# A change to a kernel

A Trainium2 kernel in raw Bass. Each change is traced through the code before it is run; then its result is given, and at the end why.

## The inputs

The reference program's inputs, by name, type and shape:

~~~text
L0_attn_a_x: float32 [8, 256, 128]
L0_attn_a_Mq: float32 [128, 512]
L0_attn_a_Mk: float32 [128, 512]
L0_attn_a_Mv: float32 [128, 128]
L0_attn_b_wq: float32 [128, 128]
L0_attn_b_w_down: float32 [128, 64]
L0_attn_b_wk_up: float32 [64, 128]
L0_attn_b_wv_up: float32 [64, 128]
L0_attn_b_wo: float32 [128, 128]
L0_ffn_w_gate: float32 [128, 8]
L0_ffn_b_gate: float32 [8]
L0_ffn_W1: float32 [8, 128, 512]
L0_ffn_b1: float32 [8, 512]
L0_ffn_W2: float32 [8, 512, 128]
L0_ffn_b2: float32 [8, 128]
~~~

## The kernel

This version passes the check below. Parts that the changes do not touch are left out, as marked.

~~~python
from contextlib import ExitStack
import numpy as np
import concourse.bass as bass
from concourse import mybir
ALU = mybir.AluOpType
ACT = mybir.ActivationFunctionType
AX = mybir.AxisListType
F32 = mybir.dt.float32
BF16 = mybir.dt.bfloat16
I32 = mybir.dt.int32
U32 = mybir.dt.uint32
P = 128
D = 128
B = 8
T = 256
NT = B * T // P
EPS = 1e-5
HA = 8
KA = 64
VA = D // HA
RT = T // HA
# ... lines 22 to 48 left out
def build(nc, x_in, Mq_in, Mk_in, Mv_in, wq_in, wdown_in, wkup_in, wvup_in, wo_in,
          wg_in, bg_in, W1_in, b1_in, W2_in, b2_in, cst_in, sel_in, out, xs_dram):
    with ExitStack() as ctx:
        def sb(name, shape, dt=F32):
            return ctx.enter_context(nc.sbuf_tensor(name, shape, dt))
        def sem(name):
            return ctx.enter_context(nc.semaphore(name))
        x = sb("x", [P, NT, D])
        xnb = sb("xnb", [P, 2, 2, D])
        xnT = sb("xnT", [D, NT + 2, P])
        xnTb = sb("xnTb", [D, 2, 2, P])
        cst = sb("cst", [P, NCST])
        def const(name):
            a, b = CST[name]
            return cst[:, a:b]
        ident = const("ident")
        stat = sb("stat", [P, 2, 2, 6])
        mv = sb("mv", [P, 2, 2, 2])
        rstd = sb("rstd", [P, 2, 2])
        consts = sb("consts", [P, 2, 2])
        Mq = sb("Mq", [D, HA * KA])
        Mk = sb("Mk", [D, HA * KA])
        Mv = sb("Mv", [D, HA * VA])
        xb = sb("xb", [D, 2, T])
        QT = sb("QT", [P, 2, HA, P])
        keys = sb("keys", [P, 2 * 2 * 4 * HA * RT])
        KH = keys[:, 0:2 * 4 * HA * RT].rearrange("p (a s j i) -> p a s j i", a=2, s=4, i=RT)
        Va = sb("Va", [P, 2, 2, HA * VA])
        E = sb("E", [P, 4, 2, 2, T])
        nmax = sb("nmax", [P, 4, 4])
        den = sb("den", [P, 4, 4])
        rden = sb("rden", [P, 4, 4])
        vs = sb("vs", [P, 4, 2, 2, HA * VA])
        OT = sb("OT", [P, 2, 2, 4, RT])
        W1 = sb("W1", [D, NE, MLP])
        W2 = sb("W2", [P, NE, MC, D])
        b1 = sb("b1", [P, NE, MLP])
        b2 = sb("b2", [P, NE, D])
        wg = sb("wg", [D, NE])
        bg = sb("bg", [P, NE])
        zeros = sb("zeros", [P, D])
        lg = sb("lg", [P, 2, NE])
        lmax = sb("lmax", [P, 2])
        lsub = sb("lsub", [P, NT, NE])
        lexp = sb("lexp", [P, NT, NE])
        route_p = sb("route_p", [P, 2, NT])
        cand = sb("cand", [P, 2, NE])
        cmax = sb("cmax", [P, 2])
        onehot = sb("onehot", [P, 2, NE])
        pair = sb("pair", [P, NE])
        sofar = sb("sofar", [P, NE])
        above = sb("above", [P, NE, NT])
        tiles = sb("tiles", [P, 4, NE])
        place = sb("place", [P, 2, NE])
        mine = sb("mine", [P, 2, NE])
        pos_f = sb("pos_f", [P, 2])
        pos = sb("pos", [P, NT], U32)
        posb = sb("posb", [P, 2, 2], U32)
        past = sb("past", [P, SLOTS, NE])
        expert_f = sb("expert_f", [P, SLOTS])
# ... lines 109 to 114 left out
        xgT = sb("xgT", [D, 2, P])
        hb = sb("hb", [P, 2, MLP])
        hT = sb("hT", [P, 2, MC, P])
        yo = sb("yo", [P, 2, D])
        yg = sb("yg", [P, NT, D])
        sel = sb("sel", [P, HB, P], BF16)
        identb = sb("identb", [P, P], BF16)
        wq = sb("wq", [D, HB * DB])
        wdown = sb("wdown", [D, LAT])
        wkv = sb("wkv", [LAT, 2 * D])
        wo = sb("wo", [D, D])
        latT = sb("latT", [LAT, T])
        turn = sb("turn", [P, 2, 2, 2, D])
        rest = sb("rest", [P, 2, 2, D])
        rest2 = sb("rest2", [P, 2, 2, D])
        qs = sb("qs", [P, 2, 2, HB, 64], BF16)
        ks = sb("ks", [P, 2, 2, HB, 64], BF16)
        vst = sb("vst", [P, 2, 2, D])
        Vb = sb("Vb", [P, 2, 2, HB, 32])
        nm = sb("nm", [P, 2, HB])
        nmr = sb("nmr", [P, 2, HB])
        ms = sb("ms", [P, 2, P], BF16)
        mT = sb("mT", [P, 2, P], BF16)
        rsum = sb("rsum", [P, 2, HB])
        OTb = vs[:, :, :, :, :].rearrange("p s h c n -> p (s h c n)").rearrange(
            "p (a q t) -> p a q t", a=2, t=T)
        spare = OT[:, :, :, :, :].rearrange("p h j s i -> p (h j s i)").rearrange("p (k u c) -> p k u c", k=2, u=2)
        att, attT = spare[:, 0, :, :], spare[:, 1, :, :]
        qT = QT[:, :, :, :].rearrange("p a j t -> p (a j t)").bitcast(BF16).rearrange(
            "p (a n t) -> p a n t", a=2, t=T)
        kT = keys[:, :].bitcast(BF16).rearrange("p (a n h t) -> p a n h t", a=2, h=2, t=T)
        Eb = E[:, :, :, :, :].rearrange("p s h c q -> p (s h c q)")[:, 0:2 * 3 * 512].rearrange(
            "p (a k c) -> p a k c", a=2, c=512)
        pb = [ctx.enter_context(nc.psum_tensor(f"bank{i}", [P, 512], F32)) for i in range(4)]
        S4 = ctx.enter_context(nc.psum_tensor("S4", [P, 4, 512], F32))
        S = [S4[:, 0:2, :], S4[:, 2:4, :]]
        loaded = sem("loaded")
        x_loaded = [sem(f"x_loaded{g}") for g in range(4)]
        stored = sem("stored")
        norm = []
        for n in range(4):
            norm.append({k: sem(f"n{n}_{k}") for k in
                         ("stats", "go", "mv", "vareps", "rstd", "xn", "xt", "xnT")})
        a_xb = sem("a_xb")
        a_proj = sem("a_proj")
        a_evd = sem("a_evd")
        a_eva = sem("a_eva")
        a_scores = sem("a_scores")
        a_max = sem("a_max")
        a_exp = sem("a_exp")
        a_rden = sem("a_rden")
        a_vs = sem("a_vs")
        a_av = sem("a_av")
        a_ot = sem("a_ot")
        a_f = sem("a_f")
        a_x = sem("a_x")
        ffn = []
        for n in range(2):
            ffn.append({k: sem(f"f{n}_{k}") for k in
                        ("logits", "chain", "chain1", "chain2", "exp", "counts", "rank", "totals", "pos", "go",
# ... lines 175 to 195 left out
        def own(n, c):
            return n == 3 or (n == 1 and isinstance(c, int) and c >= B - 2)
# ... lines 198 to 201 left out
        def waits(eng, s, value):
            if not isinstance(value, int) or value > 0:
                eng.wait_ge(s, value)
        def live(tile):
            return not isinstance(tile, int) or 0 <= tile < SLOTS
        def there(b):
            return not isinstance(b, int) or 0 <= b < B
# ... lines 209 to 216 left out
        def router_at(b, point):
            return {(5, 0): 1, (6, 0): 2, (7, 0): 3, (7, 1): 4, (7, 2): 5, (7, 3): 6, (8, 0): 7}.get(
                (b, point) if isinstance(b, int) else None)
# ... lines 220 to 253 left out
        def _(sp):
# ... lines 255 to 275 left out
            def ffn_loads(n):
                f = ffn[n]
# ... lines 278 to 292 left out
            for c in range(B):
                sp.wait_ge(ffn[1]["x"], 2 * c + 2)
                sp.dma_start(out_view[:, 2 * c:2 * c + 2, :], x[:, 2 * c:2 * c + 2, :]).then_inc(stored, 16)
            sp.wait_ge(stored, 16 * B)
        def evacuate_a(eng, p, i, bank):
            copy = eng.tensor_copy if eng.engine == mybir.EngineType.DVE else eng.copy
            j0 = 4 * bank
            if i == 0:
                src = pb[bank][:, :].rearrange("p (j t) -> p j t", j=4)
# ... lines 302 to 304 left out
            if i == 1:
                src = pb[bank][:, :].rearrange("p (j s i) -> p j s i", j=4, s=4)
                return copy(KH[:, p, :, j0:j0 + 4, :].rearrange("p s j i -> p j s i"), src)
            src = pb[bank][:, 0:HA * 32].rearrange("p (j c d) -> p j c d", j=HA, c=2)
# ... lines 309 to 311 left out
        def _(dve):
            def norm_stats(n, c, p):
                s = norm[n]
# ... lines 315 to 321 left out
            def norm_apply(n, c, p):
                s = norm[n]
                dve.wait_ge(s["rstd"], c + 1)
                if own(n, c):
                    if n == 1:
                        dve.wait_ge(copied, len(copies))
                elif isinstance(c, int) and c < 2:
                    if n > 0:
                        dve.wait_ge(norm[n - 1]["xt"], B)
                        if n == 2:
                            dve.wait_ge(ffn[0][f"scat{p}"], 16 * (NT // 2 - 2))
                else:
                    dve.wait_ge(s["xt"], c - 1)
                    if n % 2:
                        dve.wait_ge(ffn[n // 2][f"scat{p}"], (c - p) * 16)
                for u in range(2):
                    last = dve.tensor_scalar(normed(n, c, p)[:, u, :], x[:, bass.ds(c * 2 + u, 1), :].squeeze(1),
                                             mv[:, p, u, 0:1], rstd[:, p, u:u + 1], ALU.subtract, ALU.mult)
                last.then_inc(s["xn"], 1)
            def route_logits(n, c, p, bank):
                f = ffn[n]
                chain = Chain(dve, f["chain1"])
                chain.restart(c * 7)
                dve.wait_ge(f["logits"], c + 1)
                chain.link(dve.tensor_tensor(lg[:, :, :], bank[:, 0:2 * NE].rearrange("p (t e) -> p t e", e=NE),
                                             bg[:, :].unsqueeze(1).to_broadcast([P, 2, NE]), ALU.add))
                chain.link(dve.tensor_reduce(lmax[:, :], lg[:, :, :], AX.X, ALU.max))
                lmb = lmax[:, :].unsqueeze(2).to_broadcast([P, 2, NE])
                chain.inc(dve.tensor_tensor(lsub[:, bass.ds(c * 2, 2), :], lg[:, :, :], lmb, ALU.subtract))
                chain.link(dve.tensor_tensor(cand[:, :, :], lg[:, :, :], lmb, ALU.is_equal))
                chain.link(dve.tensor_tensor(cand[:, :, :], cand[:, :, :],
                                             const("order").unsqueeze(1).to_broadcast([P, 2, NE]), ALU.mult))
                chain.link(dve.tensor_reduce(cmax[:, :], cand[:, :, :], AX.X, ALU.max))
                chain.link(dve.tensor_tensor(onehot[:, :, :], cand[:, :, :],
                                             cmax[:, :].unsqueeze(2).to_broadcast([P, 2, NE]), ALU.is_equal))
                assert chain.k == 7
                dve.tensor_tensor(pair[:, :], onehot[:, 0, :], onehot[:, 1, :], ALU.add).then_inc(f["counts"], 1)
            def route_places(n, c, p, bank):
                f = ffn[n]
# ... lines 361 to 363 left out
                chain.link(dve.tensor_tensor(place[:, 0, :], bank[:, 2 * NE:3 * NE], const("region"), ALU.add))
# ... lines 365 to 367 left out
                last = dve.tensor_copy(pos[:, bass.ds(c * 2, 2)], pos_f[:, :])
                if not own(2 * n + 1, c):
                    last = dve.tensor_copy(posb[:, p, :], pos_f[:, :])
                last.then_inc(f["pos"], 1)
                chain.link(dve.tensor_tensor(sofar[:, :], sofar[:, :], pair[:, :], ALU.add))
                assert chain.k == 5
            def router_first(n, h):
                if there(h - 2): route_logits(n, h - 2, h % 2, pb[3])
            def router_second(n, h):
                if there(h - 2): route_places(n, h - 2, h % 2, pb[3])
            def a_norm(c):
                if there(c): norm_apply(0, c, c % 2)
                if there(c + 1):
                    dve.wait_ge(x_loaded[(c + 1) // 2], 16)
                    norm_stats(0, c + 1, (c + 1) % 2)
            dve.wait_ge(pool_const, 3)
            a_norm(-1)
            dve.wait_ge(x_loaded[0], 16)
            norm_stats(0, 1, 1)
            norm_apply(0, 0, 0)
            dve.wait_ge(x_loaded[1], 16)
            norm_stats(0, 2, 0)
            norm_apply(0, 1, 1)
            def a_evacuate(b, p, i):
                dve.wait_ge(a_proj, b * 5 + 2 * i + 1)
                evacuate_a(dve, p, i, 0).then_inc(a_evd, 1)
            def a_step(b, hp, p, lag, nxt):
                g = b * 4 + hp
                dve.wait_ge(a_scores, g + 1)
                dve.tensor_reduce(nmax[:, hp, :], S4[:, 2 * (hp % 2):2 * (hp % 2) + 2, :]
                                  .rearrange("p h (c q) -> p h c q", c=2), AX.X, ALU.max,
                                  negate=True).then_inc(a_max, 1)
                if nxt and hp < 3:
# ... lines 401 to 408 stand in the diff
                    if 4 * b + hp + 3 < B:
                        dve.wait_ge(x_loaded[(4 * b + hp + 3) // 2], 16)
# ... lines 411 to 425 stand in the diff
            def a_outT(g, q):
                dve.wait_ge(a_av, g + 1)
                dve.tensor_copy(OT[:, :, :, q, :], pb[2][:, 0:128].rearrange("p (h j i) -> p h j i", h=2, j=2)
                                ).then_inc(a_ot, 1)
            def a_add(b, bank=pb[3]):
                dve.wait_ge(a_f, b + 1)
                xs = x[:, bass.ds(b * 2, 2), :]
                dve.tensor_tensor(xs, xs, bank[:, 0:256].rearrange("p (h c) -> p h c", h=2), ALU.add
                                  ).then_inc(a_x, 1)
            for i in range(3):
                a_evacuate(0, 0, i)
            for b in range(3):
                if b == 2:
                    dve.wait_ge(b_loaded, 112)
                for hp in range(4):
                    a_step(b, hp, b % 2, b > 0, True)
            dve.wait_ge(w_loaded, 64)
            with dve.Fori(0, 2) as h:
                for hp in range(4):
                    a_step(h * 2 + 3, hp, 1, True, True)
                for hp in range(4):
                    a_step(h * 2 + 4, hp, 0, True, True)
            for hp in range(4):
# ... lines 449 to 461 stand in the diff
                f = ffn[n]
                chain = Chain(dve, f["chain"])
                link = chain.link
                dve.wait_ge(f["totals"], 1)
                link(dve.tensor_tensor(above[:, :, :], pb[3][:, 3 * NE:4 * NE].unsqueeze(2).to_broadcast([P, NE, NT]),
                                       const("steps").unsqueeze(1).to_broadcast([P, NE, NT]), ALU.is_gt))
                link(dve.tensor_reduce(tiles[:, 0, :], above[:, :, :], AX.X, ALU.add))
                link(dve.tensor_tensor_scan(tiles[:, 1, :], const("ones")[:, 0:NE], tiles[:, 0, :], 0.0,
                                            ALU.mult, ALU.add))
                chain.inc(dve.tensor_tensor(past[:, :, :],
                                            const("slots").unsqueeze(2).to_broadcast([P, SLOTS, NE]),
                                            tiles[:, 1, :].unsqueeze(1).to_broadcast([P, SLOTS, NE]), ALU.is_ge))
                link(dve.tensor_scalar(skip[:, :], tiles[:, 0, :], -float(P), float(REGION), ALU.mult, ALU.add))
                chain.inc(dve.tensor_reduce(expert_f[:, :], past[:, :, :], AX.X, ALU.add))
                link(dve.tensor_tensor(skipped[:, :, 0:NE - 1], past[:, :, 0:NE - 1],
                                       skip[:, 0:NE - 1].unsqueeze(1).to_broadcast([P, SLOTS, NE - 1]), ALU.mult))
                chain.inc(dve.tensor_scalar(expert[:, :], expert_f[:, :], float(NE - 1), None, ALU.min))
                link(dve.tensor_reduce(row_f[:, :], skipped[:, :, 0:NE - 1], AX.X, ALU.add))
                dve.scalar_tensor_tensor(out=row[:, :], in0=const("slots"), scalar=float(P), in1=row_f[:, :],
                                         op0=ALU.mult, op1=ALU.add).then_inc(f["table"], 1)
            def ffn_weights(n):
                f = ffn[n]
                chain = Chain(dve, f["chain"])
# ... lines 485 to 488 left out
            def ffn_tiles(n):
                f = ffn[n]
                dve.wait_ge(f["table"], 1)
                def step(s, par, held):
# ... lines 493 to 503 left out
                    if live(s - 2):
                        e2 = dve.value_load(expert[0:1, bass.ds(s - 2, 1)], min_val=0, max_val=NE - 1)
                        dve.wait_ge(f["y"], s - 1)
                        if isinstance(s, int):
# ... lines 508 to 513 left out
            def ffn_add(n, c):
                f = ffn[n]
# ... lines 516 to 519 left out
            dve.wait_ge(ffn[0]["chain1"], 7 * B)
            dve.sem_inc(ffn[0]["exp"], 1)
# ... lines 522 to 570 left out
            def b_turn_q(b):
                dve.wait_ge(bs["p1"], b + 1)
                if not isinstance(b, int) or b > 1:
# ... lines 574 to 578 left out
            def b_round(b, p):
                n, nn, nnn, l = there(b + 1), there(b + 2), there(b + 3), there(b - 1)
                if isinstance(b, int) and b == 5:
# ... lines 582 to 585 left out
                if isinstance(b, int) and b == 7:
# ... lines 587 to 590 left out
                if isinstance(b, int) and b == 5:
                    norm_apply(3, 0, 0)
                if isinstance(b, int) and b in (5, 6):
                    norm_stats(3, b - 3, (b - 3) % 2)
                if l: b_normal(b - 1, 0)
                if isinstance(b, int) and b == 7:
                    norm_apply(3, 4, 0)
# ... lines 598 to 602 left out
                if isinstance(b, int) and b == 7:
                    norm_stats(3, 5, 1)
                if l: b_normal(b - 1, 1)
                if isinstance(b, int) and b == 7:
                    norm_apply(3, 5, 1)
                b_router(b, 1, (7,), router_second)
                if isinstance(b, int) and b == 8:
                    norm_apply(3, 6, 0)
# ... lines 611 to 628 left out
                if isinstance(b, int) and b >= 7:
# ... lines 630 to 633 left out
                if isinstance(b, int) and b in (5, 6):
                    for c in ((1, 2) if b == 5 else (3,)):
                        norm_apply(3, c, c % 2)
            def b_router(b, point, rounds, what):
                if isinstance(b, int) and b in rounds:
                    what(1, router_at(b, point))
            chain0 = Chain(dve, bs["chain0"])
            for c in range(B + 1):
                if c < B:
                    ffn_add(0, c)
                    dve.wait_ge(ffn[0]["x"], 2 * c + 2)
                    norm_stats(2, c, c % 2)
                if c > 0:
                    norm_apply(2, c - 1, (c - 1) % 2)
# ... lines 648 to 657 left out
            norm_apply(3, B - 1, 1)
# ... lines 659 to 661 left out
            dve.wait_ge(ffn[1]["chain1"], 7 * B)
            dve.sem_inc(ffn[1]["exp"], 1)
# ... lines 664 to 669 left out
        def _(act):
            def norm_out(n, c, p, bank):
                s = norm[n]
                act.wait_ge(s["xt"], c + 1)
                if n % 2:
                    dst = xnTb[:, p, :, :]
                elif c < 2:
                    dst = xb[:, c, :].rearrange("p (u t) -> p u t", u=2)
                else:
                    dst = xnT[:, 2 * c:2 * c + 2, :]
                act.copy(dst, bank[:, 0:T].rearrange("p (t c) -> p t c", t=2)).then_inc(s["xnT"], 1)
            norm_out(0, 0, 0, pb[2])
            norm_out(0, 1, 1, pb[3])
            def a_evacuate(b, p, i):
                act.wait_ge(a_proj, b * 5 + 2 * i + 2)
                evacuate_a(act, p, i, 1).then_inc(a_eva, 1)
            def a_step(b, hp, p, lag, nxt):
                g = b * 4 + hp
                act.wait_ge(a_max, g + 1)
                if lag:
                    act.wait_ge(a_av, g - 3)
                    act.wait_ge(a_rden, g - 3)
                for h in range(2):
                    for c in range(2):
                        k = 2 * h + c
                        last = act.activation(E[:, hp, h, c, :], S[hp % 2][:, h, c * T:(c + 1) * T], ACT.Exp,
                                              bias=nmax[:, hp, k:k + 1], accum_out=den[:, hp, k:k + 1])
# ... lines 697 to 704 stand in the diff
                    if 4 * b + hp == 0:
                        act.wait_ge(loaded, 64)
                        act.wait_ge(sel_loaded, 16)
                    act.copy(*copies[4 * b + hp]).then_inc(copied, 1)
            for i in range(2):
                a_evacuate(0, 0, i)
            for b in range(3):
                for hp in range(4):
                    a_step(b, hp, b % 2, b > 0, True)
            with act.Fori(0, 2) as h:
                for hp in range(4):
                    a_step(h * 2 + 3, hp, 1, True, True)
                for hp in range(4):
                    a_step(h * 2 + 4, hp, 0, True, True)
            for hp in range(4):
                a_step(7, hp, 1, True, False)
            def ffn_exp(n):
                f = ffn[n]
                act.wait_ge(f["exp"], 1)
                act.activation(lexp[:, :, :], lsub[:, :, :], ACT.Exp).then_inc(f["exp"], 1)
            def ffn_tiles(n):
                f = ffn[n]
                def step(s, par, held):
                    if live(s - 3):
                        at = act.value_load(row[0:1, bass.ds(s - 3, 1)], min_val=0, max_val=ROWS - P)
                    if live(s - 1):
                        act.wait_ge(f["ht"], s)
                        waits(act, f["y"], s - 2)
                        act.activation(hT[:, 1 - par, :, :], S4[:, 3 - par, :].rearrange("p (c t) -> p c t", c=MC),
                                       ACT.Relu).then_inc(f["hT"], 1)
                    if live(s - 3):
                        act.wait_ge(f["yo"], s - 2)
# ... lines 737 to 742 stand in the diff
            def b_latent(b):
                act.wait_ge(bs["p1"], b + 1)
                waits(act, bs["p2"], b)
                act.copy(latT[:, :], pb[0][0:LAT, T:2 * T]).then_inc(bs["latT"], 1)
            def b_v(b, p):
                act.wait_ge(bs["p2"], b + 1)
                src = pb[0][:, :].rearrange("p (u i h d) -> p u i h d", u=2, i=2, d=DB)
                waits(act, bs["vb"], b - 1)
                act.copy(vst[:, p, :, :].rearrange("p u (h d) -> p u h d", d=DB), src[:, :, 1, :, :]).then_inc(bs["v"], 1)
            def b_qT(b, p, i):
                act.wait_ge(bs["tq"], b * 2 + i + 1)
                src = pb[0][:, :].bitcast(BF16).rearrange("p (n t) -> p n t", n=4)
                act.copy(qT[:, p, 4 * i:4 * i + 4, :], src).then_inc(bs["qT"], 1)
            def b_kT(b, p, i):
                act.wait_ge(bs["tk"], b * 2 + i + 1)
                src = pb[0][64:128, :].bitcast(BF16).rearrange("p (n t) -> p n t", n=4)
                act.copy(kT[64:128, p, 4 * i:4 * i + 4, 1, :], src).then_inc(bs["kTa"], 1)
            def b_exp(b, q):
                act.wait_ge(bs["st"], b * 4 + q + 1)
                waits(act, bs["pv"], b * 4 + q - 1)
                act.activation(Eb[:, q % 2, :, :], S4[:, 0:3, :], ACT.Exp, scale=SCALE_B).then_inc(bs["exp"], 1)
            def b_outT(b, p, q):
                act.wait_ge(bs["pv"], b * 4 + q + 1)
                act.copy(OTb[:, p, q, :], pb[1][:, 0:T]).then_inc(bs["ot"], 1)
            def b_round(b, p):
                n, nnn, c, l = there(b + 1), there(b + 3), there(b), there(b - 1)
# ... lines 769 to 792 left out
            def b_router(b, point):
                h = router_at(b, point)
                if h is not None:
                    norm_out(3, h - 1, (h - 1) % 2, pb[2])
            for c in range(B):
                norm_out(2, c, c % 2, pb[2 + c % 2])
# ... lines 799 to 801 left out
            norm_out(3, B - 1, 1, pb[2])
# ... lines 803 to 805 left out
        def _(pool):
# ... lines 807 to 810 left out
            pool.memset(xnT[:, NT:NT + 2, :], 0.0).then_inc(pool_const, 1)
            pool.wait_ge(pool_const, 5)
            def inverse_deviation(n, c, p):
                s = norm[n]
                pool.wait_ge(s["mv"], c + 1)
                pool.tensor_tensor(rstd[:, p, :], mv[:, p, :, 1], consts[:, 0, :], ALU.add).then_inc(s["vareps"], 1)
                pool.wait_ge(s["vareps"], c + 1)
                pool.tensor_tensor(rstd[:, p, :], rstd[:, p, :], consts[:, 1, :], ALU.pow).then_inc(s["rstd"], 1)
            def scatter(n, c, p):
                f = ffn[n]
                pool.wait_ge(f["pos"], c + 1)
                pool.sem_inc(f["go"], 1)
                for u in range(2):
                    place = pos[:, 2 * c + u:2 * c + u + 1] if own(2 * n + 1, c) else posb[:, p, u:u + 1]
                    pool.indirect_dma_start(out=xs_dram, out_offset=bass.IndirectOffsetOnAxis(place, 0),
                                            in_=normed(2 * n + 1, c, p)[:, u, :], in_offset=None).then_inc(f[f"scat{p}"], 16)
            for c in range(3):
                inverse_deviation(0, c, c % 2)
            pool.memset(Vb[:, :, :, :, :], 0.0).then_inc(bs["const"], 1)
            pool.memset(ms[:, :, :], 0.0).then_inc(bs["const"], 1)
            pool.wait_ge(bs["const"], 2)
            pool.memset(Vb[:, :, :, :, DB:DB + 1], 1.0).then_inc(bs["const"], 1)
            def a_stage(b, p):
                pool.tensor_tensor(xb[:, p, :].rearrange("p (u t) -> p u t", u=2), xnT[:, bass.ds(b * 2, 2), :],
                                   zeros[:, :].unsqueeze(1).to_broadcast([P, 2, P]), ALU.add).then_inc(a_xb, 1)
            def a_values(g, q, p, reuse):
                pool.wait_ge(a_rden, g + 1)
                if reuse:
                    pool.wait_ge(a_av, g - 3)
                v = Va[:, p, :, :].unsqueeze(1).to_broadcast([P, 2, 2, HA * VA])
                r = rden[:, q, :].rearrange("p (h c) -> p h c", h=2).unsqueeze(3).to_broadcast([P, 2, 2, HA * VA])
                pool.tensor_tensor(vs[:, q, :, :, :], v, r, ALU.mult).then_inc(a_vs, 1)
            def a_batch(b, p, lag, ahead):
                for hp in range(4):
                    if hp == 0:
                        pool.wait_ge(a_evd, b * 3 + 3)
                    if hp == (3 if isinstance(b, int) and b < 3 else 0) and ahead:
                        pool.wait_ge(a_proj, b * 5 + 5)
                        if isinstance(b, int):
                            pool.wait_ge(norm[0]["xnT"], b + 3)
# ... lines 851 to 863 stand in the diff
                a_batch(h * 2 + 3, 1, True, True)
                a_batch(h * 2 + 4, 0, True, True)
            a_batch(7, 1, True, False)
            inverse_deviation(1, 7, 1)
            scatter(0, 6, 0)
            scatter(0, 7, 1)
            pool.wait_ge(ffn[0]["table"], 1)
            pool.memset(sofar[:, :], 0.0).then_inc(pool_const, 1)
            pool.wait_ge(a_scores, 4 * B)
            pool.memset(keys[:, :], 0.0).then_inc(bs["zero"], 1)
            def gather(n, c):
                f = ffn[n]
                for t in (2 * c, 2 * c + 1):
                    pool.indirect_dma_start(out=yg[:, t, :], out_offset=None, in_=xs_dram,
                                            in_offset=bass.IndirectOffsetOnAxis(pos[:, t:t + 1], 0)
                                            ).then_inc(gathered[c], 16)
            def all_out(n):
                f = ffn[n]
                pool.wait_ge(f["out0"], 16 * ((SLOTS + 1) // 2))
                pool.wait_ge(f["out1"], 16 * (SLOTS // 2))
            all_out(0)
            for c in range(B + 1):
                if c < B:
                    gather(0, c)
                if c > 0:
                    inverse_deviation(2, c - 1, (c - 1) % 2)
            def b_stage(b, p):
                pool.tensor_tensor(xb[:, p, :].rearrange("p (u t) -> p u t", u=2), xnT[:, bass.ds(b * 2, 2), :],
                                   zeros[:, :].unsqueeze(1).to_broadcast([P, 2, P]), ALU.add).then_inc(bs["xb"], 1)
            def b_split(b, p):
# ... lines 894 to 897 left out
                if isinstance(b, int) and b == 1:
# ... lines 899 to 924 left out
            def b_round(b, p):
                if isinstance(b, int) and b == 5:
                    for c in range(2):
                        inverse_deviation(3, c, c)
                if there(b + 1):
                    b_place_v(b + 1, 1 - p)
                if there(b + 2):
                    b_split(b + 2, p)
                if isinstance(b, int) and b in (5, 6):
                    inverse_deviation(3, b - 3, (b - 3) % 2)
                if there(b + 4):
                    pool.wait_ge(bs["latT"], b + 3)
                    b_stage(b + 4, p)
                if there(b + 1):
                    b_maxima(b + 1)
                if isinstance(b, int) and b == 6:
                    scatter(1, 0, 0)
                if isinstance(b, int) and b == 7:
                    inverse_deviation(3, 4, 0)
                    scatter(1, 1, 1)
                    inverse_deviation(3, 5, 1)
                    for c in (2, 3):
                        scatter(1, c, c % 2)
                    inverse_deviation(3, 6, 0)
                    scatter(1, 4, 0)
                if isinstance(b, int) and b == 8:
                    inverse_deviation(3, 7, 1)
                    scatter(1, 5, 1)
            pool.wait_ge(norm[2]["xnT"], B)
# ... lines 954 to 962 left out
        def _(pe):
            def norm_transpose(n, c, p, bank):
                s = norm[n]
                pe.wait_ge(s["xn"], c + 1)
                if n % 2 == 0 and not (n == 0 and c < 2):
                    waits(pe, s["xnT"], c - (0 if n == 0 else 1))
                for u in range(2):
                    last = pe.transpose(bank[:, u * P:(u + 1) * P], normed(n, c, p)[:, u, :], ident)
                last.then_inc(s["xt"], 1)
            def logits(n, c, p, bank):
                pe.wait_ge(norm[2 * n + 1]["xnT"], c + 1)
                for u in range(2):
                    last = pe.matmul(bank[:, u * NE:(u + 1) * NE], xnTb[:, p, u, :], wg[:, :], start=True, stop=True)
                last.then_inc(ffn[n]["logits"], 1)
            def ranks(n, c, bank):
                f = ffn[n]
                pe.wait_ge(f["counts"], c + 1)
                waits(pe, f["chain2"], c * 5)
                pe.matmul(bank[:, 2 * NE:3 * NE], const("ones"), sofar[:, :], start=True, stop=False)
                pe.matmul(bank[:, 2 * NE:3 * NE], const("before"), pair[:, :], start=False, stop=True
                          ).then_inc(f["rank"], 1)
            def totals(n):
                f = ffn[n]
# ... lines 986 to 989 left out
            norm_transpose(0, 0, 0, pb[2])
            norm_transpose(0, 1, 1, pb[3])
            def a_project(b, p, i, free):
                if i == 0:
                    if isinstance(b, int) and b < 2:
                        pe.wait_ge(norm[0]["xnT"], b + 1)
                    else:
                        pe.wait_ge(a_xb, b - 1)
                for bank in range(2 if i < 2 else 1):
                    if free and bank == 0:
                        pe.wait_ge(a_evd, b * 3 + i)
                    if free and bank == 1:
                        pe.wait_ge(a_eva, b * 2 + i)
                    dst = pb[bank]
                    if i < 2:
                        M = (Mq, Mk)[i]
                        for j in range(4):
                            for h in range(2):
                                jq = 4 * bank + j
                                last = pe.matmul(dst[64 * h:64 * h + 64, j * P:(j + 1) * P],
                                                 M[:, jq * KA:(jq + 1) * KA], xb[:, p, h * P:(h + 1) * P],
                                                 start=True, stop=True)
                    else:
                        for j in range(HA):
                            for g in range(4):
                                last = pe.matmul(dst[32 * g:32 * g + 32, 32 * j:32 * j + 32],
                                                 xb[:, p, j * RT:(j + 1) * RT],
                                                 Mv[:, :].rearrange("p (c g d) -> p c g d", c=2, g=4)[:, :, g, :],
                                                 start=True, stop=True)
                    last.then_inc(a_proj, 1)
            def a_values_out(g, q):
                pe.wait_ge(a_vs, g + 1)
                for h in range(2):
                    for c in range(2):
                        for jp in range(4):
                            last = pe.matmul(pb[2][32 * jp:32 * jp + 32, 64 * h:64 * h + 64],
                                             vs[:, q, h, c, 32 * jp:32 * jp + 32],
                                             E[:, q, h, c, 64 * jp:64 * jp + 64], start=(c == 0), stop=(c == 1))
                last.then_inc(a_av, 1)
            def a_final(b, bank=pb[3]):
                pe.wait_ge(a_ot, b * 4 + 4)
                for h in range(2):
                    for jj in range(2):
                        last = pe.matmul(bank[:, h * P:(h + 1) * P], OT[:, h, jj, :, :],
                                         const("pick")[:, jj * P:(jj + 1) * P], start=(jj == 0), stop=(jj == 1))
                last.then_inc(a_f, 1)
            def a_step(b, hp, p, lag, nxt):
                g = b * 4 + hp
                if hp >= 2 or lag:
                    pe.wait_ge(a_exp, g - 1)
                if hp == 0:
                    pe.wait_ge(a_evd, b * 3 + 3)
                    pe.wait_ge(a_eva, b * 2 + 2)
                for c in range(2):
                    for h in range(2):
                        rows = slice(64 * h, 64 * h + 64)
                        last = pe.matmul(S[hp % 2][:, h, c * T:(c + 1) * T],
                                         KH[rows, p, hp, 4 * c:4 * c + 4, :],
                                         QT[rows, p, :, hp * RT:(hp + 1) * RT], start=True, stop=True)
# ... lines 1049 to 1069 stand in the diff
            for i in range(3):
                a_project(0, 0, i, i > 0)
            for b in range(3):
                if b == 2:
                    pe.wait_ge(b_loaded, 112)
                for hp in range(4):
                    a_step(b, hp, b % 2, b > 0, True)
            pe.wait_ge(w_loaded, 64)
            with pe.Fori(0, 2) as h:
                for hp in range(4):
                    a_step(h * 2 + 3, hp, 1, True, True)
                for hp in range(4):
                    a_step(h * 2 + 4, hp, 0, True, True)
            for hp in range(4):
# ... lines 1084 to 1094 stand in the diff
            ranks(0, 7, pb[3])
            totals(0)
            def ffn_tiles(n):
                f = ffn[n]
                pe.wait_ge(f["table"], 1)
                def step(s, par, held):
                    e, before, e2 = None, *(held or (None, None))
                    if live(s - 2) and e2 is None:
                        e2 = pe.value_load(expert[0:1, bass.ds(s - 2, 1)], min_val=0, max_val=NE - 1)
                    if live(s):
                        e = pe.value_load(expert[0:1, bass.ds(s, 1)], min_val=0, max_val=NE - 1)
                    def fetch():
                        if isinstance(s, int):
                            pe.wait_ge(f[f"in{1 - par}"], 16 * ((s + 1) // 2 + 1))
                        else:
                            pe.wait_ge(f[f"in{1 - par}"], (s + 1 - (1 - par)) * 8 + 16)
                        waits(pe, f["xgT"], s + 1)
                        pe.transpose(pb[0][:, 0:P], xg[:, 1 - par, :], ident).then_inc(f["xt"], 1)
                    first = isinstance(s, int) and s == 0
                    if live(s + 1) and not first:
                        fetch()
                    if live(s):
                        pe.wait_ge(f["xgT"], s + 1)
# ... lines 1118 to 1139 left out
            def b_q(b, p):
                if isinstance(b, int) and b < 2:
                    pe.wait_ge(norm[2]["xnT"], b + 1)
# ... lines 1143 to 1219 left out
            def b_round(b, p):
                n, nn, nnn, c, l = there(b + 1), there(b + 2), there(b + 3), there(b), there(b - 1)
# ... lines 1222 to 1240 left out
                if n and router_at(b, 0) is not None:
                    pe.wait_ge(norm[3]["xnT"], router_at(b, 0))
                    waits(pe, ffn[1]["pos"], router_at(b, 0) - 1)
# ... lines 1244 to 1294 left out
            def router_first(h):
# ... lines 1296 to 1301 left out
                if there(h - 2):
                    waits(pe, ffn[1]["pos"], h - 2)
                    logits(1, h - 2, h % 2, pb[3])
                if there(h - 1):
                    waits(pe, norm[3]["xnT"], h - 1)
                    norm_transpose(3, h - 1, (h - 1) % 2, pb[2])
            def router_second(h):
                if there(h - 2):
                    ranks(1, h - 2, pb[3])
            def b_router(b, point, rounds, what):
                if isinstance(b, int) and b in rounds:
# ... lines 1313 to 1317 left out
            for c in range(B):
                norm_transpose(2, c, c % 2, pb[2 + c % 2])
# ... lines 1320 to 1333 left out
def _constants():
# ... lines 1335 to 1337 left out
    cols["pick"] = np.concatenate([np.eye(P) * ((i // VA) % 2 == jj)[:, None] for jj in range(2)], 1)
# ... lines 1339 to 1382 left out
~~~

## The check

Each version is built for the chip and then run in the instruction-level simulator with its race detector on. The run must end, and the outputs must be finite and agree with the reference within bounds. A version can fail by a data race, a semaphore race, a deadlock, NaN or inf, wrong values, a read of memory that it has not written, or a refusal by the build. The simulator fills memory that was never written with NaN and refuses most reads of bytes that still belong to an earlier tile.

## Change 1, to the kernel above

~~~diff
--- before.py
+++ after.py
@@ -401,8 +401,6 @@
                     a_evacuate(b + 1, 1 - p, hp)
                 if hp or lag:
                     a_recip(b * 4 + hp - 1, (hp + 3) % 4)
-                if hp == 2 and lag:
-                    a_add(b - 1)
                 if hp >= 2 or lag:
                     a_outT(g - 2, (hp + 2) % 4)
                 if isinstance(b, int) and 4 * b + hp + 2 < B:
@@ -411,15 +409,17 @@
                         norm_stats(0, 4 * b + hp + 3, (hp + 3) % 2)
                     norm_apply(0, 4 * b + hp + 2, hp % 2)
                 if hp == 0 and there(b - 2):
+                    norm_apply(1, b - 2, p)
+                if hp == 1 and there(b - 2):
                     route_logits(0, b - 2, p, pb[3])
-                if hp == 1 and there(b - 2):
+                if hp == 2 and there(b - 2):
                     route_places(0, b - 2, p, pb[3])
-                if hp == 2 and there(b - 1):
+                if hp == 3 and lag:
+                    a_add(b - 1)
+                if hp == 3 and there(b - 1):
                     dve.wait_ge(a_x, b)
                     dve.sem_inc(norm[1]["go"], 1)
                     norm_stats(1, b - 1, 1 - p)
-                if hp == 3 and there(b - 1):
-                    norm_apply(1, b - 1, 1 - p)
             def a_recip(g, q):
                 dve.wait_ge(a_exp, g + 1)
                 dve.reciprocal(rden[:, q, :], den[:, q, :]).then_inc(a_rden, 1)
@@ -449,13 +449,14 @@
                 a_step(7, hp, 1, True, False)
             a_recip(31, 3)
             a_outT(30, 2)
-            route_logits(0, 6, 0, pb[3])
+            norm_apply(1, 6, 0)
             a_outT(31, 3)
             a_add(7, pb[0])
             dve.wait_ge(a_x, 8)
             norm_stats(1, 7, 1)
+            route_logits(0, 6, 0, pb[3])
+            norm_apply(1, 7, 1)
             route_places(0, 6, 0, pb[3])
-            norm_apply(1, 7, 1)
             route_logits(0, 7, 1, pb[3])
             route_places(0, 7, 1, pb[3])
             def ffn_table(n):
@@ -697,8 +698,8 @@
                 last.then_inc(a_exp, 1)
                 if nxt and hp < 2:
                     a_evacuate(b + 1, 1 - p, hp)
-                if hp == 3 and there(b - 1):
-                    norm_out(1, b - 1, 1 - p, pb[3])
+                if hp == 0 and there(b - 2):
+                    norm_out(1, b - 2, p, pb[3])
                 if isinstance(b, int) and 4 * b + hp + 2 < B:
                     norm_out(0, 4 * b + hp + 2, hp % 2, pb[3])
                 if isinstance(b, int) and 4 * b + hp < len(copies):
@@ -737,6 +738,7 @@
                         act.dma_start(xs_dram[bass.ds(at, P), :], yo[:, 1 - par, :]
                                       ).then_inc(f[f"out{1 - par}"], 16)
                 slot_steps(act, step, SLOTS + 2)
+            norm_out(1, 6, 0, pb[1])
             norm_out(1, 7, 1, pb[1])
             ffn_exp(0)
             ffn_tiles(0)
@@ -851,13 +853,13 @@
                         a_stage(b + 2, p)
                     if isinstance(b, int) and 4 * b + hp + 3 < B:
                         inverse_deviation(0, 4 * b + hp + 3, (hp + 3) % 2)
-                    a_values(b * 4 + hp, hp, p, lag)
-                    if hp == 2 and there(b - 1):
-                        inverse_deviation(1, b - 1, 1 - p)
-                    if hp == (3 if isinstance(b, int) and b == 2 else 2) and there(b - 2):
+                    if hp == 3 and there(b - 2):
                         if isinstance(b, int) and b == 2:
                             pool.wait_ge(slots_zero, 16)
                         scatter(0, b - 2, p)
+                    if hp == 3 and there(b - 1):
+                        inverse_deviation(1, b - 1, 1 - p)
+                    a_values(b * 4 + hp, hp, p, lag)
             for b in range(3):
                 a_batch(b, b % 2, b > 0, True)
             with pool.Fori(0, 2) as h:
@@ -1049,21 +1051,21 @@
                 last.then_inc(a_scores, 1)
                 if nxt and hp < 3:
                     a_project(b + 1, 1 - p, hp, True)
-                if hp == 2 and lag:
+                if hp >= 2 or lag:
+                    if not (hp == 2 and not lag):
+                        pe.wait_ge(a_ot, g - 2)
+                    a_values_out(g - 2, (hp + 2) % 4)
+                if hp == 0 and there(b - 2):
+                    pe.wait_ge(a_x, b - 1)
+                    norm_transpose(1, b - 2, p, pb[3])
+                if hp == 1 and there(b - 2): logits(0, b - 2, p, pb[3])
+                if hp == 2 and there(b - 2): ranks(0, b - 2, pb[3])
+                if hp == 3 and lag:
                     if there(b - 2):
                         pe.wait_ge(ffn[0]["pos"], b - 1)
                     if isinstance(b, int) and b == 1:
                         pe.wait_ge(norm[0]["xnT"], B)
                     a_final(b - 1)
-                if hp >= 2 or lag:
-                    if not (hp == 2 and not lag):
-                        pe.wait_ge(a_ot, g - 2)
-                    a_values_out(g - 2, (hp + 2) % 4)
-                if hp == 0 and there(b - 2): logits(0, b - 2, p, pb[3])
-                if hp == 1 and there(b - 2): ranks(0, b - 2, pb[3])
-                if hp == 3 and there(b - 1):
-                    pe.wait_ge(a_x, b)
-                    norm_transpose(1, b - 1, 1 - p, pb[3])
                 if isinstance(b, int) and 4 * b + hp + 2 < B:
                     norm_transpose(0, 4 * b + hp + 2, hp % 2, pb[3])
             pe.wait_ge(pool_const, 5)
@@ -1084,11 +1086,14 @@
                 a_step(7, hp, 1, True, False)
             pe.wait_ge(a_ot, 30)
             a_values_out(30, 2)
-            logits(0, 6, 0, pb[3])
+            norm_transpose(1, 6, 0, pb[1])
             pe.wait_ge(a_ot, 31)
             a_values_out(31, 3)
             a_final(7, pb[0])
+            pe.wait_ge(ffn[0]["pos"], 6)
+            logits(0, 6, 0, pb[3])
             ranks(0, 6, pb[3])
+            pe.wait_ge(norm[1]["xnT"], 7)
             norm_transpose(1, 7, 1, pb[1])
             pe.wait_ge(ffn[0]["pos"], 7)
             logits(0, 7, 1, pb[3])
~~~

### Trace

1. Hunks in order.
- DVE `a_step`: `a_add(b - 1)` goes from hp 2, before `a_outT`, to hp 3, after it. `norm_apply(1, ...)` goes from hp 3 of batch c+1 to hp 0 of batch c+2. `route_logits` goes to hp 1 and `route_places` to hp 2. Touched, among others: `pb[3]`, `x`, `OT`, and semaphores `a_f`, `a_x`, `a_ot`.
- DVE tail: `norm_apply(1, 6, 0)` is added, and the routing of 6 moves after the statistics of 7.
- ACT `a_step`: `norm_out(1, b - 2, p, pb[3])` at hp 0.
- ACT tail: `norm_out(1, 6, 0, pb[1])` is added.
- Pool `a_batch`: `scatter` and `inverse_deviation(1, ...)` now stand at hp 3, before `a_values`.
- PE `a_step`: `a_values_out` comes first, then transpose at hp 0, logits at hp 1, ranks at hp 2 and `a_final` at hp 3.
- PE tail: the transpose of 6 goes into `pb[1]`, with added waits on `pos` and `xnT`.

2. Does the Pool order deadlock? At b=1, hp=3 (g=7), `inverse_deviation(1, 0, 0)` waits for `mv` 1, and `a_values(7)` now stands behind it. `mv` 1 comes from DVE `norm_stats(1, 0, 0)` at hp 3, after `a_add(0)`, which waits `a_f` >= 1. PE `a_final(0)` at hp 3 stands after `a_values_out(5)`, which needs `a_vs` 6, the increment of `a_values(5)` at Pool hp 1. `a_values(7)` is first needed by `a_values_out(7)` at b=2, hp 1. Nothing in the chain needs the delayed instruction, so there is no cycle here.

3. Does hp 0 of a later batch deadlock? Take b=2, g=8. PE issues the scores and the projection, then `a_values_out(6)` (needs `a_vs` 7, from Pool hp 2 of batch 1), then waits `a_x` 1 and `xn` 1. DVE reaches `norm_apply(1, 0, 0)` after `a_outT(6)`, which needs `a_av` 7 from the PE instruction just before the transpose. Its `rstd` comes from Pool at b=1, hp 3. ACT `norm_out(1, 0, 0, pb[3])` needs `xt` 1 and comes after its `Exp`. At hp 1, logits waits `xnT` 1, already on its way. Every wait points backwards.

4. Is `norm_apply` safe for its buffer with the later scatter? For c=4 in the Fori form, DVE at b=6, hp 0 waits `scat0` at (4-0)*16 = 64, which is two scatters of two DMAs each. These are scatter(0) at b=2, hp 3 and scatter(2) at b=4, hp 3, so both are issued before. It closes on `dve.wait_ge(ffn[n // 2][f"scat{p}"], (c - p) * 16)`.

5. Is `pb[3]` shared without order? At b=1 the early transposes of `norm[0]` fall at hp 0 and 1, since 4+hp+2 < 8. `a_final(0)` at hp 3 waits `norm[0]["xnT"]` for 8, so ACT has read them. For b >= 2, the route_places read of `pb[3]` at hp 2 precedes `a_final` through `pe.wait_ge(ffn[0]["pos"], b - 1)`. The next user, the transpose at hp 0, waits `a_x`. Ranks wait `counts`, incremented after the logits were read. The bank holds up.

6. What does the move of `a_final` do to its operand? `OT = sb("OT", [P, 2, 2, 4, RT])` has four slots q and no batch axis. The write is `a_outT(g - 2, (hp + 2) % 4)`, into `OT[:, :, :, q, :]`. The read is `OT[:, h, jj, :, :]`, all four slots. Batch 0 fills slot 0 at g=2 (hp 2), slot 1 at g=3, slot 2 at b=1 hp 0 and slot 3 at b=1 hp 1; `a_ot` then reads 4.

7. Next, b=1, hp 2, g=6. PE waits `a_ot` 4 and issues `a_values_out(4)`, making `a_av` 5. No `a_final` stands before it now. DVE `a_outT(4, 0)` waits `a_av` 5 and writes slot 0 with batch 1's output, making `a_ot` 5. Batch 0's slot 0 has not yet been read by `a_final(0)`.

8. Then b=1, hp 3, g=7. PE waits `a_ot` g-2 = 5, so the overwrite of slot 0 is complete. It issues `a_values_out(5)`, whose last matmul raises `a_av` to 6, then `a_final(0)` with `pe.wait_ge(a_ot, b * 4 + 4)`, that is 4, already met. So `a_final(0)` reads slot 0 of batch 1 on every schedule: an ordered but wrong value.

9. Is slot 1 at least ordered? DVE `a_outT(5, 1)` needs only `a_av` 6, raised by the PE instruction before `a_final(0)`. It writes `OT[:, :, :, 1, :]`. `a_final(0)` reads that slot while waiting for `a_ot` 4 only; 6 would be needed to put the write first. For the read to come first, DVE would need `a_f` 1 before the copy, but its `a_f` wait is in `a_add(0)`, after `a_outT(5, 1)` in DVE's stream. Neither direction has a wait. The Trainium skill's architecture overview says the engines run in parallel and synchronize only through semaphores, so this is an unordered DVE write against a PE read of the same SBUF bytes.

10. Could the removed order have stood elsewhere? Before the change, `a_final(b - 1)` preceded `a_values_out(4b)` on PE, so `a_av` carried the ordering to DVE's copy into slot 0. The diff moves it behind two `a_values_out` calls. It recurs at every b from 1 to 7. `a_final(7)` in the tail has no later `a_outT` and is sound.

11. Tail, briefly. PE `norm_transpose(1, 6, 0, pb[1])` waits `xn` 7, given by DVE's `norm_apply(1, 6, 0)` after `a_outT(30, 2)`, which only needs `a_av` 31 from earlier on PE. ACT evacuates `pb[1]`, and PE waits `xnT` 7 before the next transpose into it. `pos` 6 was raised at b=7, hp 2. No deadlock appears there.

12. Weighing. No cycle of waits was found in the printed lines. Two faults share one cause: slot 0 of `OT` is replaced before `a_final` reads it (wrong values on every schedule, visible only in the final comparison), and slot 1 is written by `a_outT(4b + 1)` with no order against `a_final(b - 1)`. The second exists regardless of timing and is met during the run, first at b=1, hp 3, before outputs are compared. The forecast is a data race on `OT` between the Vector engine's copy and the Tensor engine's matmul, with wrong values as the fault that would follow.

Verdict before the run: it fails with a data race (chance of passing: 3 in 100).

### Result

The version failed with a data race.

~~~text
RaceCondition: Single-core race (core 0)
WRITE(OT) without proper synchronization with prior op READ(OT) which is PE instruction #337, but this WRITE is only synchronized with PE instructions through #336.
Prior Instruction I-5264 :  PE Matmult wait:S[a_ot]>=4 out=[dt.float32@bank3_set:[[512, 128], [1, 128]]] in=[dt.float32@cst_set+128:[[791, 128], [1, 128]], dt.float32@OT_set:[[512, 128], [1, 128]]] start_tensor_calc=True stop_tensor_calc=False tile_size=(128, 128) tile_position=(0, 0) 
Current Instruction I-433 : DVE TensorCopy wait:S[a_av]>=6 out=[dt.float32@OT_set+32:[[512, 128], [128, 4], [1, 32]]] in=[dt.float32@bank2_set:[[512, 128], [1, 128]]]  update:S[a_ot]++1
~~~

## Trying a fix

Step 9 found it: DVE I-433 (`a_av` >= 6) is `a_outT(5, 1)`, and PE I-5264 (`a_ot` >= 4), instruction #337, is `a_final(0)`. Step 8's ordered overwrite shares the cause. Alternating `OT` by batch cures both without moving `a_final` back.

~~~diff
--- before.py
+++ after.py
@@ -81,4 +81,6 @@
         vs = sb("vs", [P, 4, 2, 2, HA * VA])
         OT = sb("OT", [P, 2, 2, 4, RT])
+        OT1 = sb("OT1", [P, 2, 2, 4, RT])
+        OTs = [OT, OT1]
         W1 = sb("W1", [D, NE, MLP])
         W2 = sb("W2", [P, NE, MC, D])
@@ -403,5 +405,5 @@
                     a_recip(b * 4 + hp - 1, (hp + 3) % 4)
                 if hp >= 2 or lag:
-                    a_outT(g - 2, (hp + 2) % 4)
+                    a_outT(g - 2, (hp + 2) % 4, p if hp >= 2 else 1 - p)
                 if isinstance(b, int) and 4 * b + hp + 2 < B:
                     if 4 * b + hp + 3 < B:
@@ -424,7 +426,7 @@
                 dve.wait_ge(a_exp, g + 1)
                 dve.reciprocal(rden[:, q, :], den[:, q, :]).then_inc(a_rden, 1)
-            def a_outT(g, q):
+            def a_outT(g, q, p):
                 dve.wait_ge(a_av, g + 1)
-                dve.tensor_copy(OT[:, :, :, q, :], pb[2][:, 0:128].rearrange("p (h j i) -> p h j i", h=2, j=2)
+                dve.tensor_copy(OTs[p][:, :, :, q, :], pb[2][:, 0:128].rearrange("p (h j i) -> p h j i", h=2, j=2)
                                 ).then_inc(a_ot, 1)
             def a_add(b, bank=pb[3]):
@@ -449,7 +451,7 @@
                 a_step(7, hp, 1, True, False)
             a_recip(31, 3)
-            a_outT(30, 2)
+            a_outT(30, 2, 1)
             norm_apply(1, 6, 0)
-            a_outT(31, 3)
+            a_outT(31, 3, 1)
             a_add(7, pb[0])
             dve.wait_ge(a_x, 8)
@@ -1029,9 +1031,9 @@
                                              E[:, q, h, c, 64 * jp:64 * jp + 64], start=(c == 0), stop=(c == 1))
                 last.then_inc(a_av, 1)
-            def a_final(b, bank=pb[3]):
+            def a_final(b, p, bank=pb[3]):
                 pe.wait_ge(a_ot, b * 4 + 4)
                 for h in range(2):
                     for jj in range(2):
-                        last = pe.matmul(bank[:, h * P:(h + 1) * P], OT[:, h, jj, :, :],
+                        last = pe.matmul(bank[:, h * P:(h + 1) * P], OTs[p][:, h, jj, :, :],
                                          const("pick")[:, jj * P:(jj + 1) * P], start=(jj == 0), stop=(jj == 1))
                 last.then_inc(a_f, 1)
@@ -1066,5 +1068,5 @@
                     if isinstance(b, int) and b == 1:
                         pe.wait_ge(norm[0]["xnT"], B)
-                    a_final(b - 1)
+                    a_final(b - 1, 1 - p)
                 if isinstance(b, int) and 4 * b + hp + 2 < B:
                     norm_transpose(0, 4 * b + hp + 2, hp % 2, pb[3])
@@ -1090,5 +1092,5 @@
             pe.wait_ge(a_ot, 31)
             a_values_out(31, 3)
-            a_final(7, pb[0])
+            a_final(7, 1, pb[0])
             pe.wait_ge(ffn[0]["pos"], 6)
             logits(0, 6, 0, pb[3])
~~~

Batch b now writes the buffer that `a_final(b - 1)` does not read. Reuse at batch b + 2 waits for `a_av` from `a_values_out`, which PE issues after `a_final(b)`, so that direction is ordered too. No count changes. The new buffer takes 2 KiB per partition, and the printed tensors likely leave room. `spare` keeps its view of `OT`. The main risk is a later fault that the early stop hid, in the moved routing or in left-out lines. Chance of passing: 77 in 100.

The patched version passed the check.

The pass confirms that the new order of `a_final` runs without a race, a deadlock or wrong values in the simulator; the patched version was not run on a chip. The patch cures the fault, since the next batch's writes of slots 0 and 1 now go to the buffer that `a_final` does not read, and adds no wait. It gives up 2 KiB per partition for `OT1` and no part of the change. The forecast's doubt about room is settled by the build.

## Why change 1 failed

The deciding rule, in the Trainium skill's architecture overview, is that engines are ordered only through semaphores. Before the change `a_final(b - 1)` stood before `a_values_out(4b)`, so the `a_av` wait of `a_outT` covered its reads; the tensor page says matmuls complete in program order. A chip would be harmed (not run): slot 0 already holds batch 1 when `a_final(0)` reads it.

The trace in hindsight. The forecast was right. Step 9 decided it and holds. Steps 7 and 8 add the ordered overwrite of slot 0, and their counts recount correctly. The run stopped at the race, so that overwrite was not observed, though the second buffer removes it as well. Step 5 rests partly on left-out lines, the start of `route_places` and its wait on `rank`; step 4 on the left-out definition of `normed`. The pass of the patched version, which keeps the new order, answers the deadlock questions of steps 2, 3 and 11 in the simulator.

To carry over. When a read of a buffer is moved later on its engine, recheck whether the next writer of those bytes still waits, directly or through other waits, for something ordered after that read; here `a_av` ceased to cover `a_final` once it stood behind two later `a_values_out` calls.
